# A change to a kernel

A Trainium2 kernel in raw Bass. Each change is traced through the code before it is run; then its result is given, and at the end why.

## The inputs

From the reference program:

~~~python
kernel_name = 'mk_adaln_d1_jaxref_r2_6effe8'
~~~

The reference program's inputs, by name, type and shape:

~~~text
L0_attn_x: float32 [4, 2048, 512]
L0_attn_W_qkv: float32 [512, 1536]
L0_attn_b_qkv: float32 [1536]
L0_attn_W_proj: float32 [512, 512]
L0_attn_b_proj: float32 [512]
L0_ffn_attn_mask: bool [2048, 2048]
L0_ffn_Wg: float32 [512, 16]
L0_ffn_Wq: float32 [16, 512, 64]
L0_ffn_bq: float32 [16, 64]
L0_ffn_Wkv: float32 [16, 512, 128]
L0_ffn_bkv: float32 [16, 128]
L0_ffn_Wo: float32 [16, 64, 512]
L0_ffn_bo: float32 [512]
L0_ffn_ln_g: float32 [512]
L0_ffn_ln_b: float32 [512]
L0_c: float32 [4, 512]
L0_wmod: float32 [512, 3072]
~~~

## The kernel

This version passes the check below. Parts that the changes do not touch are left out, as marked.

~~~python
from contextlib import ExitStack
import concourse.bass as bass
from concourse import mybir
ALU = mybir.AluOpType
ACT = mybir.ActivationFunctionType
AX = mybir.AxisListType
F32 = mybir.dt.float32
F16 = mybir.dt.float16
BF16 = mybir.dt.bfloat16
P = 128
EPS = 1e-5
W_SCALE = 64.0
M_SCALE = 256.0
# ... lines 14 to 20 stand in the diff
    H = C // HS
    HG = P // HS
    NG = H // HG
    KC = C // P
    NT = T // P
    QC = 512
    TPC = QC // P
    NC_ = T // QC
    GW = HG * 3 * HS
    R = 3 * HS
    RM = R + 2
    SCALE = float(HS) ** -0.5
    STEPS = [(cq, kt) for cq in range(NC_) for kt in range(TPC * (cq + 1))]
# ... lines 34 to 46 left out
            if stage in steps and at + steps[stage] == s:
                return cq
        return None
# ... lines 50 to 56 stand in the diff
        if g < 2:
            return {s: g * T0 + k for k, s in enumerate((2, 8, 16, 24, 30))}
        if g == (2 if last else 3):
# ... lines 60 to 95 left out
    w16_d = nc.dram_tensor("w_qkv_halves", (P, 2, KC, N_QKV), F16, kind="Internal").ap()
    with ExitStack() as ctx:
        def sb(name, shape, dt):
            return ctx.enter_context(nc.sbuf_tensor(name, shape, dt))
# ... lines 100 to 124 stand in the diff
        mpart = sb("mpart", [P, HG, NT, NC_], F32)
        nmax = sb("nmax", [P, HG * NT], F32)
        nm16 = sb("nm16", [P, 2, HG * NT], F16)
        mrow = sb("mrow", [P, P], F16)
        ident = sb("ident", [P, P], F32)
        ident16 = sb("ident16", [P, P], F16)
# ... lines 131 to 162 left out
        NBK = 3
        ps_scores = [ctx.enter_context(nc.psum_tensor(f"ps_scores{i}", [P, QC], F32)) for i in range(NBK)]
# ... lines 165 to 185 stand in the diff
        scores_done, exp_done, prob_used, pair_sum, pair_used = (
            sem(n) for n in ("scores_done", "exp_done", "prob_used", "pair_sum", "pair_used"))
        sums_left, recip_done, out_normed, out_hi, out_split, end_split = (
            sem(n) for n in ("sums_left", "recip_done", "out_normed", "out_hi", "out_split", "end_split"))
        tail_x_bias, tail_x1_sum, tail_stats1, tail_rstd1, tail_x1_shift, tail_stats2, tail_rstd2, tail_done = (
            sem(n) for n in ("tail_x_bias", "tail_x1_sum", "tail_stats1", "tail_rstd1", "tail_x1_shift",
# ... lines 192 to 194 left out
        def ring_base(b):
            return NS * HG if isinstance(b, int) and b == 0 else NS * HG + RING * b - NT
# ... lines 197 to 202 stand in the diff
            return body(B - 1, first=False, last=True)
        block = ctx.enter_context(nc.Block())
        @block.sync
        def _(sp):
            def load_x(b, t, to=None):
                if not isinstance(b, int):
                    sp.wait_ge(mod_st, 32)
                sp.dma_start(xs[:, t % 2, :] if to is None else to, x[b, t * P:(t + 1) * P, :]).then_inc(x_ld[t % 2], 16)
            def load_columns(b):
                with nc.allow_non_contiguous_dma(reason="a batch's columns of the modulation, 1024 words"):
# ... lines 213 to 222 stand in the diff
            sp.dma_start(stage_wqkv, w_qkv.rearrange("(k p) n -> p k n", p=P)).then_inc(w_ld, 16)
            sp.dma_start(stage_wproj, w_proj.rearrange("(k p) n -> p k n", p=P)).then_inc(w_ld, 16)
            sp.dma_start(stage_wmod, w_mod.rearrange("(k p) n -> p k n", p=P)).then_inc(wm_ld, 16)
            for t in range(2):
# ... lines 227 to 234 stand in the diff
            sp.dma_start(mod_d[:, 0:2, :], rows[:, 0:2, :]).then_inc(mod_st, 16)
            sp.wait_ge(mod_st, 16)
            load_columns(0)
            for t in range(2, NT):
                sp.wait_ge(head_norm, t - 1)
# ... lines 240 to 250 stand in the diff
                    sp.dma_start(qk[R + i:R + i + 1, par, 0, :, :].rearrange("p h (t q) -> p (h t) q", q=P),
                                 mrow[i * HG * NT:(i + 1) * HG * NT, :]).then_inc(max_dma, 16)
            def tail_loads(b, t, xs_use, count):
# ... lines 254 to 262 left out
                if t % 2 == 0:
# ... lines 264 to 266 left out
                    sp.dma_start(otin[:, t // 2 % 2], ot_d[b, :, :, :, t * P:(t + 2) * P]).then_inc(ot_ld[t // 2 % 2], 16)
                sp.wait_ge(xs_use, count)
                load_x(b, t)
            def store_out(b, t):
                sp.wait_ge(tail_done, NT * b + t + 1)
                sp.wait_ge(mod_st, 32)
                sp.dma_start(out[b, t * P:(t + 1) * P, :], tail_buffers(b, t)[2]).then_inc(out_dma[t % 2], 16)
            def end_attention(t):
                sp.wait_ge(tail_stats1, NT * (B - 1) + t - 2)
                sp.dma_start(otin[:, t // 2 % 2, 0:NG - 1], ot_d[B - 1, :, 0:NG - 1, :, t * P:(t + 2) * P]).then_inc(
# ... lines 277 to 285 stand in the diff
                        cq = leaving(s, "store", bool(own))
                        if cq == NC_ - 1 and g == 0 and not first:
                            store_ot(b - 1, NG - 1, cq)
# ... lines 289 to 317 left out
                            load_x(b + 1, t)
            def store_ot(b, g, cq):
# ... lines 320 to 325 stand in the diff
                store_out(B - 1, t)
            for i in range(2):
                sp.wait_ge(out_dma[i], 16 * B * NT // 2)
        @block.gpsimd
        def _(pool):
# ... lines 331 to 347 left out
            def inv_std(dst, src):
                pool.tensor_tensor(vare[:, 0, :], src[:, 1:2], eps_t[:], ALU.add)
                pool.drain()
                return pool.tensor_tensor(dst, vare[:, 0, :], neg_half[:], ALU.pow)
# ... lines 352 to 366 stand in the diff
                                   hT[:, 0, :, t * P:(t + 1) * P], ALU.subtract).then_inc(head_done, 1)
            def add_pair(G, j):
                s = PAIRS[j]
                for p in range(2):
                    pool.wait_ge(exp_done, HG * (NS * G + s + 1) + 2 * p + 2)
                    pool.wait_ge(pair_used, wait_value(NP * G + j))
                    pool.tensor_tensor(psum2[:, p], prob[:, s % 3, p], prob[:, (s + 1) % 3, p],
                                       ALU.add).then_inc(pair_sum, 1)
            def out_norm(G, cq):
                pool.wait_ge(recip_done, TPC * (NC_ * G + cq + 1))
                pool.tensor_tensor(osum[:], osum[:], dsum[:], ALU.mult).then_inc(out_normed, 1)
# ... lines 378 to 401 left out
            def tail_inverse1(b, t):
# ... lines 403 to 405 left out
                pool.tensor_tensor(x_, x1_, bc[:, 5, :], ALU.add).then_inc(tail_x1_shift, 1)
# ... lines 407 to 410 left out
            for t in range(NT + 1):
                if t < NT:
                    pool.drain()
# ... lines 414 to 422 stand in the diff
            pool.drain().then_inc(scale_rows, 1)
            def body(b, first, last):
                jobs = job_base(b)
                n = 0
                bank0 = ring_first(b)
                for g in range(NG):
# ... lines 429 to 436 stand in the diff
                    uses = {}
                    for s in range(NS):
                        if nxt:
# ... lines 440 to 445 left out
                        for stage in (0, 1, 3):
                            if s - 2 * stage in tail:
                                t = tail[s - 2 * stage]
                                job = jobs + t // 2 + (NT // 2 if t >= 2 * T0 and not last else 0)
# ... lines 450 to 476 left out
        def _(act):
# ... lines 478 to 481 left out
            act.activation(wp16[:, 0], stage_wproj, ACT.Copy, scale=W_SCALE).then_inc(w_hi, 1)
            act.wait_ge(col_ld, 32)
            act.wait_ge(wproj_split, 1)
            for t in range(NT):
# ... lines 486 to 488 left out
                for k in range(KC):
                    scaled = act.activation(x1[:, t % 2, k * P:(k + 1) * P], ring[t % NBK][:, k * P:(k + 1) * P],
                                            ACT.Identity, bias=colmod[:, 0, k:k + 1], scale=colmod[:, 1, k:k + 1])
                scaled.then_inc(turn_free, 1)
# ... lines 493 to 528 stand in the diff
                        for h in range(HG):
                            p = h // 2
                            act.wait_ge(scores_done, HG * S + h + 1)
                            act.wait_ge(prob_used, wait_value(S - 2 if s >= 3 else NS * G))
                            if s < 3:
                                act.wait_ge(pair_sum, wait_value(2 * NP * G))
                            elif nxt and (s - 3 in PAIRS or s - 4 in PAIRS):
                                j = PAIRS.index(s - 3 if s - 3 in PAIRS else s - 4)
# ... lines 537 to 544 stand in the diff
                        out = leaving(s, "leave", bool(own))
                        if out is not None:
# ... lines 547 to 551 left out
            def head_high(b, t):
                act.wait_ge(head_scaled, NT * (b - 1) + t + 1)
                act.copy(hT[:, 0, :, t * P:(t + 1) * P],
                         x1[:, t % 2, :].rearrange("p (k q) -> p k q", k=KC)).then_inc(head_hi, 1)
# ... lines 556 to 567 left out
        def _(dve):
# ... lines 569 to 627 left out
            def head_evac(b, t, use, n):
                if t == 0:
                    dve.wait_ge(col_ld, 32 * (b + 1))
                    for i in range(2):
                        dve.wait_ge(out_dma[i], wait_value(16 * (NT // 2 * (b - 2) + T0)))
                dve.wait_ge(head_done, wait_value(NT * b + t - 1))
                dve.wait_ge(ring_full, use + 1)
                h32 = x1[:, t % 2, :].rearrange("p (k q) -> p k q", k=KC)
                src = ring[n % NBK][:, :].rearrange("p (k q) -> p k q", k=KC)
                for k in range(KC):
                    normed = dve.tensor_scalar(h32[:, k, :], src[:, k, :], colmod[:, 1, k:k + 1], colmod[:, 0, k:k + 1],
# ... lines 639 to 680 stand in the diff
                dve.wait_ge(ring_full, use + 1)
                dve.tensor_reduce(mpart[:, h, qt, kc:kc + 1], ring[n % NBK][:, 0:w], AX.X, ALU.max).then_inc(ring_free, 1)
            def maxima(G):
                dve.drain()
                dve.wait_ge(max_turned, wait_value(G))
                dve.tensor_reduce(nmax[:], mpart[:].rearrange("p h t k -> p (h t) k"), AX.X, ALU.max, negate=True)
                dve.drain()
                dve.tensor_scalar(nm16[:, 0, :], nmax[:], 1.0 / M_SCALE, None, ALU.mult)
                dve.drain()
                dve.scalar_tensor_tensor(nm16[:, 1, :], nmax[:], 1.0 / M_SCALE, nm16[:, 0, :], ALU.mult,
                                         ALU.subtract).then_inc(max_split, 1)
# ... lines 692 to 751 left out
            def tail_third(b, t):
# ... lines 753 to 758 left out
                dve.scalar_tensor_tensor(x1_, wk_, rstd2[:, i, :], x_, ALU.mult, ALU.add).then_inc(tail_done, 1)
            for t in range(2, NT):
# ... lines 761 to 768 stand in the diff
            maxima(0)
            def body(b, first, last):
                jobs = job_base(b)
                base = ring_base(b)
                n = 0
                bank0 = ring_first(b)
                for g in range(NG):
# ... lines 776 to 782 stand in the diff
                        units = plan[s] if nxt else []
                        for u, h in units[:2]:
                            unit_max(h, u, base + n, bank0 + n)
# ... lines 786 to 839 left out
        def _(pe):
# ... lines 841 to 843 left out
            for j in range(6):
                for k in range(KC):
                    mm = pe.matmul(mod_banks[j][0:B, :], cT[:, k, :], stage_wmod[:, k, j * C:(j + 1) * C],
                                   start=(k == 0), stop=(k == KC - 1))
                mm.then_inc(mod_mm, 1)
            def head_turn(b, t, use, n):
                pe.wait_ge(head_norm, NT * b + t + 1)
                pe.wait_ge(ring_free, wait_value(use - NBK + 1))
                for k in range(KC):
                    mm = pe.transpose(ring[n % NBK][:, k * P:(k + 1) * P], wk[:, t % 2, k * P:(k + 1) * P], ident[:])
                mm.then_inc(ring_full, 1)
            def turn_maxima(G):
# ... lines 856 to 898 stand in the diff
            def proj(b, t, use, n):
                if t == 0:
                    pe.wait_ge(wproj_split, 1)
                pe.wait_ge(ot_ld[t // 2 % 2], 16 * (NT // 4 * b + t // 4 + 1))
                pe.wait_ge(ring_free, use - NBK + 1)
                q = t % 2 * P
                i = 0
                for a, w in ((0, 0), (0, 1), (1, 0)):
                    for k in range(NG):
# ... lines 908 to 913 left out
                        mm = pe.matmul(ring[n % NBK][:, :], att, wp16[:, w, k, :],
# ... lines 915 to 917 left out
            def scores(G, par, s, h):
# ... lines 919 to 921 left out
                diag = kt >= TPC * cq
                k = HG * s + h
                pe.wait_ge(exp_done, wait_value(HG * NS * G + (k - NBK + 1 if k >= NBK else 0)))
                mm = pe.matmul(ps_scores[k % NBK][:, 0:w], qk[0:RM, par, 1, h, kt * P:(kt + 1) * P],
                               qk[0:RM, par, 0, h, cq * QC + q0:(cq + 1) * QC], start=True, stop=not diag)
                if diag:
                    mm = pe.matmul(ps_scores[k % NBK][:, 0:P], identb[:], mask_kq[:], start=False, stop=True)
                mm.then_inc(scores_done, 1)
            def values(G, par, s, paired):
# ... lines 931 to 935 left out
                for h in range(HG):
                    mm = pe.matmul(ps_out[h * HS:(h + 1) * HS, q0:QC], v32[:, par, kt, h * HS:(h + 1) * HS],
# ... lines 938 to 941 left out
            def denominators(G, s, paired):
                cq, kt = STEPS[s]
                if s - 2 in PAIRS and paired:
                    j = PAIRS.index(s - 2)
                    for h in range(HG):
                        if h % 2 == 0:
                            pe.wait_ge(pair_sum, 2 * (NP * G + j) + h // 2 + 1)
                        mm = pe.matmul(ps_den[h * HS:(h + 1) * HS, :], ones[:], psum2[:, h // 2, h % 2, :],
                                       start=kt == 2, stop=False)
                    mm.then_inc(pair_used, 1)
                if kt >= TPC * cq or not paired:
                    q0 = P * max(kt - TPC * cq, 0)
                    for h in range(HG):
                        mm = pe.matmul(ps_den[h * HS:(h + 1) * HS, q0:QC], ones[:],
                                       prob[:, s % 3, h // 2, h % 2, 0:QC - q0], start=kt == 0,
                                       stop=kt == TPC * (cq + 1) - 1)
                    mm.then_inc(prob_used, 1)
            for t in range(NT):
                pe.wait_ge(head_norm, t + 1)
                if t >= NBK:
                    pe.wait_ge(turn_free, t - NBK + 1)
                for k in range(KC):
# ... lines 964 to 976 stand in the diff
                bank0 = ring_first(b)
                for g in range(NG):
                    G = NG * b + g
                    par = g % 2
                    nxt = not (last and g == NG - 1)
# ... lines 982 to 992 stand in the diff
                        pe.wait_ge(scale_rows, 1)
                    tail, head, own = tail_at(g, first, last), head_at(g, last), own_at(g, last)
# ... lines 995 to 1017 stand in the diff
                            n += 1
                        if s in head:
                            head_turn(b + 1, head[s], base + n, bank0 + n)
                            n += 1
                return n + bank0
            n = batches(body)
            for t in range(NT - TPC, NT):
                proj(B - 1, t, ring_base(B - 1) + n - ring_first(B - 1), n)
# ... lines 1026 to 1041 stand in the diff
    from concourse import mybir as _mybir
# ... lines 1043 to 1050 stand in the diff
        args.append(nc.dram_tensor(f"in_{name}_dram", a.shape, _mybir.dt.from_np(a.dtype), kind="ExternalInput").ap())
    out = nc.dram_tensor("out_0_dram", inputs["L0_attn_x"].shape, _mybir.dt.float32, kind="ExternalOutput").ap()
    adaln_block_kernel(nc, *args, out)
    r = _run(nc, [arrays], core_ids=[0])
    return r.results[0]["out_0_dram"]
~~~

## The check

Each version is built for the chip and then run in the instruction-level simulator with its race detector on. The run must end, and the outputs must be finite and agree with the reference within bounds. A version can fail by a data race, a semaphore race, a deadlock, NaN or inf, wrong values, a read of memory that it has not written, or a refusal by the build. The simulator fills memory that was never written with NaN and refuses most reads of bytes that still belong to an earlier tile.

## Change 1, to the kernel above

~~~diff
--- before.py
+++ after.py
@@ -14,7 +14,7 @@
 MASKED = -1e30
 def wait_value(count):
     return max(count, 0) if isinstance(count, int) else count
-def adaln_block_kernel(nc, x, w_qkv, b_qkv, w_proj, b_proj, ln_g, ln_b, c, w_mod, rope_cos, rope_sin, out):
+def adaln_block_kernel(nc, x, w_qkv, b_qkv, w_proj, b_proj, ln_g, ln_b, c, w_mod, b_cols, rope, out):
     B, T, C = x.shape
     N_QKV = w_qkv.shape[1]
     HS = 32
@@ -50,7 +50,6 @@
     T0 = (NT - NT // 3 - 1) // 2
     HEAD_AT = {6 + 2 * k: k for k in range(NT)}
     OWN_AT = {start + 2 * k: TPC * cq + k for cq, start in enumerate((12, 20, 31)) for k in range(TPC)}
-    LATE_TURNS = {(0, 1): NT - 3, (0, 3): NT - 2, (1, 1): NT - 1}
     def tail_at(g, first, last):
         if first:
             return {}
@@ -100,25 +99,23 @@
         def sem(name):
             return ctx.enter_context(nc.semaphore(name))
         hT = sb("hT", [P, 2, KC, T], F16)
-        wg = sb("wg", [P, 2, 2, KC, GW], F16)
+        wg = sb("wg", [P, 2, KC, GW], F16)
         wp16 = sb("wp16", [P, 2, KC, C], F16)
         qk = sb("qk", [P, 2, 2, HG, T], F16)
         v32 = sb("v32", [P, 2, NT, HG * HS], F32)
         prob = sb("prob", [P, 3, 2, 2, QC], F32)
         psum2 = sb("psum2", [P, 2, 2, QC], F32)
         bc = sb("bc", [P, 6, C], F32)
-        bg = sb("bg", [P, 2, GW], F32)
-        cos_sb = sb("cos_sb", [P, NT, HS // 2], F32)
-        sin_sb = sb("sin_sb", [P, NT, HS], F32)
+        bv = sb("bv", [P, HG * HS], F32)
+        bqk = sb("bqk", [P, NG * 2], F32)
+        turn = sb("turn", [P, 2, 2, QC], F32)
         xs = sb("xs", [P, 2, C], F32)
         wk = sb("wk", [P, 2, C], F32)
         x1 = sb("x1", [P, 2, C], F32)
         otin = sb("otin", [P, 2, NG, 2, 2 * P], F16)
-        qk32 = sb("qk32", [P, 3, 2 * HG, HS], F32)
-        ropeA = sb("ropeA", [P, 2, 2 * HG, HS], F32)
-        ropeB = sb("ropeB", [P, 2 * HG, HS], F32)
-        ropeR = qk32[:].rearrange("p s (h two) n -> p s h two n", two=2)
-        qk16 = sb("qk16", [P, 3, HG, 2 * R], F16)
+        xr = sb("xr", [P, 2, QC], F32)
+        xw = sb("xw", [P, 2, QC], F32)
+        half = sb("half", [P, 2, 2, QC], F16)
         osum = sb("osum", [P, QC], F32)
         dsum = sb("dsum", [P, QC], F32)
         ot16 = sb("ot16", [P, 2, QC], F16)
@@ -165,21 +162,21 @@
         ps_out = ctx.enter_context(nc.psum_tensor("ps_out", [P, QC], F32))
         ps_den = ctx.enter_context(nc.psum_tensor("ps_den", [P, QC], F32))
         ring = [ctx.enter_context(nc.psum_tensor(f"ring{i}", [P, QC], F32)) for i in range(NBK)]
-        SHIFT = -NT % NBK
         mod_banks = ps_scores + [ps_out, ps_den, ring[2]]
-        ps_tr = [bank[:].bitcast(F16) for bank in (ps_out, ps_den)]
         c_ld, w_ld, wm_ld, row_ld, rope_ld = (sem(n) for n in ("c_ld", "w_ld", "wm_ld", "row_ld", "rope_ld"))
         w_hi, wqkv_split, wproj_split, w_st = (sem(n) for n in ("w_hi", "wqkv_split", "wproj_split", "w_st"))
         consts, silu_e, silu_done, mod_mm, mod_row, mod_st, scale_rows = (
             sem(n) for n in ("consts", "silu_e", "silu_done", "mod_mm", "mod_row", "mod_st", "scale_rows"))
         turn_done, turn_free = sem("turn_done"), sem("turn_free")
         col_ld, bc_ld, ot_dma = (sem(n) for n in ("col_ld", "bc_ld", "ot_dma"))
-        x_ld, ot_ld, out_dma, wg_ld = ([sem(f"{n}{i}") for i in range(2)]
-                                       for n in ("x_ld", "ot_ld", "out_dma", "wg_ld"))
+        x_ld, ot_ld, out_dma = ([sem(f"{n}{i}") for i in range(2)] for n in ("x_ld", "ot_ld", "out_dma"))
+        wg_ld = sem("wg_ld")
         head_stat, head_rstd, head_norm, head_scaled, head_hi, head_done = (
             sem(n) for n in ("head_stat", "head_rstd", "head_norm", "head_scaled", "head_hi", "head_done"))
-        qkv_mm, qkv_evac, rope_a, rope_r, hi2_done, lo_done, qk_tr, tr_evac = (
-            sem(n) for n in ("qkv_mm", "qkv_evac", "rope_a", "rope_r", "hi2_done", "lo_done", "qk_tr", "tr_evac"))
+        qk_mm, v_mm, x_evac, v_evac, sin_done, turned, hi_done, lo_done = (
+            sem(n) for n in ("qk_mm", "v_mm", "x_evac", "v_evac", "sin_done", "turned", "hi_done", "lo_done"))
+        swap_dma, turn_ld = ([sem(f"{n}{i}") for i in range(2)] for n in ("swap_dma", "turn_ld"))
+        stack_dma = [sem(f"stack_dma{i}") for i in range(2)]
         ring_full, ring_free = sem("ring_full"), sem("ring_free")
         max_split, max_turned, max_rows, max_dma = (
             sem(n) for n in ("max_split", "max_turned", "max_rows", "max_dma"))
@@ -197,6 +194,9 @@
         def ring_first(b):
             return ring_base(b if isinstance(b, int) and b == 0 else 1) % NBK
         assert RING % NBK == 0
+        assert NC_ == 4 and NBK == 3
+        def job(G, c, kind):
+            return 2 * (NC_ * G + c) + kind
         def batches(body):
             for b in range(B - 1):
                 body(b, first=b == 0, last=False)
@@ -213,10 +213,10 @@
                     for i in range(2):
                         sp.dma_start(colmod[:, i, :], mod_d[b, i, :].rearrange("(k p) -> p k", p=P)).then_inc(col_ld, 16)
             def load_group(g):
-                sp.dma_start(wg[:, g % 2].rearrange("p a k n -> p (a k) n"), w16_d[:, :, :, g * GW:(g + 1) * GW].rearrange(
-                    "p a k n -> p (a k) n")).then_inc(wg_ld[g % 2], 16)
-                sp.dma_start(bg[:, g % 2, :], b_qkv[g * GW:(g + 1) * GW].rearrange("(a n) -> a n", a=1).to_broadcast(
-                    [P, GW])).then_inc(wg_ld[g % 2], 16)
+                sp.dma_start(wg[:].rearrange("p a k n -> p (a k) n"), w16_d[:, :, :, g * GW:(g + 1) * GW].rearrange(
+                    "p a k n -> p (a k) n")).then_inc(wg_ld, 16)
+                sp.dma_start(bv[:], b_qkv[g * GW + 2 * P:(g + 1) * GW].rearrange("(a n) -> a n", a=1).to_broadcast(
+                    [P, P])).then_inc(wg_ld, 16)
             with nc.allow_non_contiguous_dma(reason="c transposed, 2048 words"):
                 for k in range(KC):
                     sp.dma_start(cT[:, k, :], c[:, k * P:(k + 1) * P].rearrange("b p -> p b")).then_inc(c_ld, 16)
@@ -227,8 +227,7 @@
                 sp.dma_start(xs[:, t, :], x[0, t * P:(t + 1) * P, :]).then_inc(x_ld[t], 16)
             for i, row in enumerate((b_proj, ln_g, ln_b)):
                 sp.dma_start(prow[:, i, :], row.rearrange("(a n) -> a n", a=1).to_broadcast([B, C])).then_inc(row_ld, 16)
-            sp.dma_start(cos_sb[:], rope_cos.rearrange("(t p) n -> p t n", p=P)).then_inc(rope_ld, 16)
-            sp.dma_start(sin_sb[:], rope_sin.rearrange("(t p) n -> p t n", p=P)).then_inc(rope_ld, 16)
+            sp.dma_start(bqk[:], b_cols).then_inc(rope_ld, 16)
             sp.wait_ge(wqkv_split, 1)
             sp.dma_start(w16_d, stage_w16).then_inc(w_st, 16)
             sp.wait_ge(mod_row, 1)
@@ -240,11 +239,39 @@
                 load_x(0, t)
                 if t == 3:
                     sp.wait_ge(w_st, 16)
-                    for g in range(2):
-                        load_group(g)
+                    load_group(0)
                     sp.wait_ge(mod_row, 2)
                     sp.dma_start(mod_d[:, 2:8, :], rows[:, 2:8, :]).then_inc(mod_st, 16)
             sp.wait_ge(mod_st, 32)
+            def load_turn(S):
+                if S >= 2:
+                    sp.wait_ge(turned, 2 * (S - 1))
+                c = S % NC_
+                sp.dma_start(turn[:, S % 2], rope[:, :, c * QC:(c + 1) * QC]).then_inc(turn_ld[S % 2], 16)
+            def swap_partners(G, c, kind):
+                j = job(G, c, kind)
+                sp.wait_ge(x_evac, j + 1)
+                for lo in (0, P // 2):
+                    hi = P // 2 - lo
+                    sp.dma_start(xw[lo:lo + P // 2, j % 2, :], xr[hi:hi + P // 2, j % 2, :]).then_inc(swap_dma[j % 2], 16)
+            def stack_halves(G, c, kind):
+                j = job(G, c, kind)
+                sp.wait_ge(lo_done, j + 1)
+                for r, a in enumerate((0, 0, 1) if kind == 0 else (0, 1, 0)):
+                    sp.dma_start(qk[r * HS:(r + 1) * HS, G % 2, kind, :, c * QC:(c + 1) * QC],
+                                 half[:, kind, a, :]).then_inc(stack_dma[kind], 16)
+            def qkv(G, before):
+                for c in range(NC_):
+                    swap_partners(G, c, 0)
+                    if c > 0:
+                        stack_halves(G, c - 1, 1)
+                    if G < NG * B - 1 or c < NC_ - 1:
+                        load_turn(NC_ * G + c + 1)
+                    swap_partners(G, c, 1)
+                    if c == 0 and before is not None:
+                        maxima_rows(before, before % 2)
+                    stack_halves(G, c, 0)
+                stack_halves(G, NC_ - 1, 1)
             def maxima_rows(G, par):
                 sp.wait_ge(max_rows, G + 1)
                 for i in range(2):
@@ -277,9 +304,12 @@
                     ot_ld[t // 2 % 2], 16)
             def body(b, first, last):
                 for g in range(NG):
-                    maxima_rows(NG * b + g, g % 2)
+                    if last and g == NG - 1:
+                        maxima_rows(NG * b + g, g % 2)
+                    else:
+                        qkv(NG * b + g + 1, NG * b + g)
                     if not (last and g >= NG - 2):
-                        sp.wait_ge(qkv_evac, NT * (NG * b + g + 1))
+                        sp.wait_ge(v_evac, NC_ * (NG * b + g + 2))
                         load_group((g + 2) % NG)
                     tail, head, own = tail_at(g, first, last), head_at(g, last), own_at(g, last)
                     for s in range(NS):
@@ -320,6 +350,9 @@
                 sp.wait_ge(out_split, NC_ * (NG * b + g) + cq + 1)
                 sp.wait_ge(mod_st, 32)
                 sp.dma_start(ot_d[b, :, g, :, cq * QC:(cq + 1) * QC], ot16[:]).then_inc(ot_dma, 16)
+            load_turn(0)
+            qkv(0, None)
+            load_group(1)
             batches(body)
             end_attention(NT - 2)
             for t in range(NT - TPC, NT):
@@ -352,15 +385,12 @@
             def head_tile(b, t):
                 pool.wait_ge(head_stat, NT * b + t + 1)
                 inv_std(rstd[:, t % 2, :], mv[:, t % 2, :]).then_inc(head_rstd, 1)
-            def rope_tile(G, t):
-                N = NT * G + t
-                pool.wait_ge(qkv_evac, N + 1)
-                pool.wait_ge(rope_r, wait_value(N - 1))
-                pool.tensor_tensor(
-                    ropeA[:, t % 2].rearrange("p n (m two) -> p n m two", two=2),
-                    qk32[:, t % 3].rearrange("p n (m two) -> p n m two", two=2),
-                    cos_sb[:, t:t + 1, :].rearrange("p o (m one) -> p o m one", one=1).to_broadcast(
-                        [P, 2 * HG, HS // 2, 2]), ALU.mult).then_inc(rope_a, 1)
+            def sines(G, c, kind):
+                j = job(G, c, kind)
+                S = NC_ * G + c
+                pool.wait_ge(turn_ld[S % 2], 16 * (S // 2 + 1))
+                pool.wait_ge(swap_dma[j % 2], 32 * (j // 2 + 1))
+                pool.tensor_tensor(xw[:, j % 2, :], xw[:, j % 2, :], turn[:, S % 2, 1, :], ALU.mult).then_inc(sin_done, 1)
             def head_low(b, t):
                 pool.wait_ge(head_hi, NT * b + t + 1)
                 pool.tensor_tensor(hT[:, 1, :, t * P:(t + 1) * P], x1[:, t % 2, :].rearrange("p (k q) -> p k q", k=KC),
@@ -414,9 +444,9 @@
                     head_tile(0, t)
                 if t >= 1:
                     head_low(0, t - 1)
-            pool.wait_ge(rope_ld, 32)
-            for t in range(NT):
-                rope_tile(0, t)
+            for c in range(NC_):
+                for kind in range(2):
+                    sines(0, c, kind)
             for par in range(2):
                 pool.drain()
                 pool.memset(qk[R:RM, par, 1, :, :], M_SCALE)
@@ -429,8 +459,9 @@
                     G = NG * b + g
                     nxt = not (last and g == NG - 1)
                     if nxt:
-                        for t in range(NT):
-                            rope_tile(G + 1, t)
+                        for c in range(NC_):
+                            for kind in range(2):
+                                sines(G + 1, c, kind)
                     pool.drain()
                     tail, head, own = tail_at(g, first, last), head_at(g, last), own_at(g, last)
                     plan = unit_plan(tail, head)
@@ -493,36 +524,41 @@
                 act.drain()
                 act.copy(hT[:, 0, :, t * P:(t + 1) * P],
                          x1[:, t % 2, :].rearrange("p (k q) -> p k q", k=KC)).then_inc(head_hi, 1)
-            def second_hi(G, t):
-                N = NT * G + t
-                act.wait_ge(rope_r, N + 1)
-                act.wait_ge(qk_tr, wait_value(N - 2))
-                act.copy(qk16[:, t % 3, :, HS:2 * HS], ropeR[:, t % 3, :, 0, :])
-                act.copy(qk16[:, t % 3, :, R + 2 * HS:R + 3 * HS], ropeR[:, t % 3, :, 1, :]).then_inc(hi2_done, 1)
-            def transposed(G, par, t):
-                act.wait_ge(qk_tr, NT * G + t + 1)
-                act.copy(qk[0:R, par, :, :, t * P:(t + 1) * P].rearrange("p two h q -> p (two h) q"),
-                         ps_tr[t % 2][0:R, :].rearrange("p (n q) -> p n q", q=P)).then_inc(tr_evac, 1)
-            def qkv(G, par):
-                for t in range(NT):
-                    if t < NT:
-                        second_hi(G, t)
-                    if t >= 3:
-                        transposed(G, par, t - 3)
+            def leave_qk(G, g, c, kind):
+                j = job(G, c, kind)
+                act.wait_ge(qk_mm, j + 1)
+                act.wait_ge(lo_done, wait_value(j - 1))
+                act.activation(xr[:, j % 2, :], ps_scores[kind][:, :], ACT.Identity, bias=bqk[:, 2 * g + kind:2 * g + kind + 1],
+                               scale=1.0 / W_SCALE).then_inc(x_evac, 1)
+            def high(G, c, kind):
+                j = job(G, c, kind)
+                act.wait_ge(turned, j + 1)
+                act.wait_ge(stack_dma[kind], 48 * (NC_ * G + c))
+                act.copy(half[:, kind, 0, :], xr[:, j % 2, :]).then_inc(hi_done, 1)
+            def qkv(G, g, before):
+                for c in range(NC_):
+                    leave_qk(G, g, c, 0)
+                    if c > 0:
+                        high(G, c - 1, 1)
+                    leave_qk(G, g, c, 1)
+                    if c == 0 and before is not None:
+                        maxima(before)
+                    high(G, c, 0)
+                high(G, NC_ - 1, 1)
             def maxima(G):
                 act.wait_ge(max_turned, G + 1)
                 act.wait_ge(max_dma, 32 * G)
                 act.copy(mrow[:], ring[0][:, 0:P // 2].bitcast(F16)).then_inc(max_rows, 1)
-            qkv(0, 0)
-            for t in range(NT - 3, NT):
-                transposed(0, 0, t)
+            act.wait_ge(rope_ld, 16)
+            qkv(0, 0, None)
             def body(b, first, last):
                 for g in range(NG):
                     G = NG * b + g
-                    maxima(G)
-                    if not (last and g == NG - 1):
-                        qkv(G + 1, (g + 1) % 2)
                     nxt = not (last and g == NG - 1)
+                    if nxt:
+                        qkv(G + 1, (g + 1) % NG, G)
+                    else:
+                        maxima(G)
                     for s, (cq, kt) in enumerate(STEPS):
                         w = QC - P * max(kt - TPC * cq, 0)
                         S = NS * G + s
@@ -537,8 +573,6 @@
                                 act.wait_ge(pair_sum, 2 * (NP * G + j) + p + 1)
                             act.activation(prob[:, s % 3, p, h % 2, 0:w], ps_scores[(HG * s + h) % NBK][:, 0:w], ACT.Exp,
                                            scale=SCALE).then_inc(exp_done, 1)
-                            if (s, h) in LATE_TURNS and not (last and g == NG - 1):
-                                transposed(G + 1, (g + 1) % 2, LATE_TURNS[s, h])
                         if s - 1 in head_at(g, last):
                             head_high(b + 1, head_at(g, last)[s - 1])
                         own = own_at(g, last)
@@ -639,42 +673,36 @@
                                                ALU.mult, ALU.add)
                 normed.then_inc(ring_free, 1)
                 dve.drain().then_inc(head_scaled, 1)
-            def qkv(G, g, par):
-                for t in range(NT + 2):
-                    N = NT * G + t
-                    if t < NT:
-                        dve.wait_ge(qkv_mm, N + 1)
-                        dve.wait_ge(hi2_done, wait_value(N if t == 0 else N - 1))
-                        src = ps_scores[(t + SHIFT) % NBK][:, 0:GW].rearrange("p (h n) -> p h n", h=HG)
-                        bias = bg[:, par, :].rearrange("p (h n) -> p h n", h=HG)
-                        dve.scalar_tensor_tensor(qk32[:, t % 3].rearrange("p (h two) n -> p h (two n)", h=HG),
-                                                 src[:, :, 0:2 * HS], 1.0 / W_SCALE, bias[:, :, 0:2 * HS],
-                                                 ALU.mult, ALU.add)
-                        dve.scalar_tensor_tensor(v32[:, par, t, :].rearrange("p (h n) -> p h n", h=HG),
-                                                 src[:, :, 2 * HS:3 * HS], 1.0 / W_SCALE, bias[:, :, 2 * HS:3 * HS],
-                                                 ALU.mult, ALU.add).then_inc(qkv_evac, 1)
-                    if 1 <= t <= NT:
-                        dve.wait_ge(rope_a, N)
-                        dve.tensor_tensor(ropeR[:, (t - 1) % 3].rearrange("p h two n -> p (h two) n"),
-                                          ropeA[:, (t - 1) % 2], ropeB[:], ALU.add).then_inc(rope_r, 1)
-                    if t >= 2:
-                        u = (t - 2) % 3
-                        dve.tensor_tensor(qk16[:, u, :, 2 * HS:3 * HS], ropeR[:, u, :, 0, :], qk16[:, u, :, 0:HS],
-                                          ALU.subtract)
-                        dve.tensor_tensor(qk16[:, u, :, R + HS:R + 2 * HS], ropeR[:, u, :, 1, :],
-                                          qk16[:, u, :, R:R + HS], ALU.subtract).then_inc(lo_done, 1)
-                    dve.drain()
-                    if t < NT:
-                        swapped = qk32[:, t % 3].rearrange("p n (m two) -> p n m two", two=2)[:, :, :, ::-1]
-                        dve.tensor_tensor(ropeB[:].rearrange("p n (m two) -> p n m two", two=2), swapped,
-                                          sin_sb[:, t:t + 1, :].rearrange("p o (m two) -> p o m two", two=2).to_broadcast(
-                                              [P, 2 * HG, HS // 2, 2]), ALU.mult)
-                    if 1 <= t <= NT:
-                        u = (t - 1) % 3
-                        dve.wait_ge(qk_tr, wait_value(N - 3))
-                        dve.tensor_copy(qk16[:, u, :, :].rearrange("p h (two r) -> p h two r", two=2)[:, :, :, 0:HS],
-                                        ropeR[:, u])
-                    dve.drain()
+            def cosines(G, c, kind):
+                j = job(G, c, kind)
+                S = NC_ * G + c
+                dve.wait_ge(turn_ld[S % 2], 16 * (S // 2 + 1))
+                dve.wait_ge(swap_dma[j % 2], 32 * (j // 2 + 1))
+                dve.tensor_tensor(xr[:, j % 2, :], xr[:, j % 2, :], turn[:, S % 2, 0, :], ALU.mult)
+            def turned_sum(G, c, kind):
+                j = job(G, c, kind)
+                dve.drain()
+                dve.wait_ge(sin_done, j + 1)
+                dve.tensor_tensor(xr[:, j % 2, :], xr[:, j % 2, :], xw[:, j % 2, :], ALU.add).then_inc(turned, 1)
+            def low(G, c, kind):
+                j = job(G, c, kind)
+                dve.wait_ge(hi_done, j + 1)
+                dve.tensor_tensor(half[:, kind, 1, :], xr[:, j % 2, :], half[:, kind, 0, :], ALU.subtract).then_inc(lo_done, 1)
+            def leave_v(G, c):
+                dve.wait_ge(v_mm, NC_ * G + c + 1)
+                bias = bv[:].rearrange("p (o n) -> p o n", o=1).to_broadcast([P, TPC, P])
+                dve.scalar_tensor_tensor(v32[:, G % 2, TPC * c:TPC * (c + 1), :],
+                                         ps_scores[2][:].rearrange("p (t n) -> p t n", t=TPC), 1.0 / W_SCALE, bias,
+                                         ALU.mult, ALU.add).then_inc(v_evac, 1)
+            def qkv(G):
+                for c in range(NC_):
+                    cosines(G, c, 0)
+                    turned_sum(G, c, 0)
+                    cosines(G, c, 1)
+                    low(G, c, 0)
+                    turned_sum(G, c, 1)
+                    leave_v(G, c)
+                    low(G, c, 1)
             def unit_max(h, u, use, n):
                 qt, kc = UNITS[u]
                 w = min(QC, P * (qt + 1) - QC * kc)
@@ -761,8 +789,7 @@
                 head_stats(0, t, t // 2)
                 dve.wait_ge(turn_done, t - 1)
                 head_normed(0, t)
-            dve.wait_ge(rope_ld, 32)
-            qkv(0, 0, 0)
+            qkv(0)
             for u in range(NS):
                 for h in range(HG):
                     unit_max(h, u, HG * u + h, HG * u + h)
@@ -776,7 +803,7 @@
                     G = NG * b + g
                     nxt = not (last and g == NG - 1)
                     if nxt:
-                        qkv(G + 1, (g + 1) % NG, (g + 1) % 2)
+                        qkv(G + 1)
                     tail, head, own = tail_at(g, first, last), head_at(g, last), own_at(g, last)
                     plan = unit_plan(tail, head)
                     for s in range(NS):
@@ -856,43 +883,45 @@
                 pe.wait_ge(max_split, G + 1)
                 pe.transpose(ring[0][:, 0:P // 2].bitcast(F16), nm16[:].rearrange("p a n -> p (a n)"),
                              ident16[:]).then_inc(max_turned, 1)
-            def qkv(G, g, before, loads):
-                pe.wait_ge(wg_ld[g % 2], loads)
-                if before is not None:
-                    pe.wait_ge(sums_left, NC_ * (before - 1) + NC_)
-                for t in range(NT):
-                    qkv_tile(G, g, t)
-                    if t == 1 and before is not None:
+            def qkv(G, before):
+                pe.wait_ge(wg_ld, 32 * (G + 1))
+                for c in range(NC_):
+                    for kind in range(2):
+                        qk_job(G, c, kind)
+                    if c == 0 and before is not None:
                         turn_maxima(before)
-                    if t >= 3:
-                        turn_tile(G, t - 3)
-            def qkv_tile(G, g, t):
-                pe.wait_ge(qkv_evac, wait_value(NT * G + t - NBK + 1))
+                    v_job(G, c)
+            def qk_job(G, c, kind):
+                if c > 0:
+                    pe.wait_ge(x_evac, job(G, c - 1, kind) + 1)
                 i = 0
                 for a, w in ((0, 0), (0, 1), (1, 0)):
                     for k in range(KC):
-                        mm = pe.matmul(ps_scores[(t + SHIFT) % NBK][:, 0:GW], hT[:, a, k, t * P:(t + 1) * P],
-                                       wg[:, g % 2, w, k, :], start=(i == 0), stop=(i == 3 * KC - 1))
+                        mm = pe.matmul(ps_scores[kind][:, :], wg[:, w, k, kind * P:(kind + 1) * P],
+                                       hT[:, a, k, c * QC:(c + 1) * QC], start=(i == 0), stop=(i == 3 * KC - 1))
                         i += 1
-                mm.then_inc(qkv_mm, 1)
-            def turn_tile(G, t):
-                N = NT * G + t
-                pe.wait_ge(lo_done, N + 1)
-                pe.wait_ge(hi2_done, N + 1)
-                pe.wait_ge(tr_evac, wait_value(N - 1))
-                for two in range(2):
-                    for h in range(HG):
-                        o = (two * HG + h) * P
-                        mm = pe.transpose(ps_tr[t % 2][0:R, o:o + P], qk16[:, t % 3, h, two * R:(two + 1) * R],
-                                          ident16[:])
-                mm.then_inc(qk_tr, 1)
-            def unit_scores(h, u, par, use, n):
+                mm.then_inc(qk_mm, 1)
+            def v_job(G, c):
+                if c > 0:
+                    pe.wait_ge(v_evac, NC_ * G + c)
+                for t in range(TPC * c, TPC * (c + 1)):
+                    i = 0
+                    for a, w in ((0, 0), (0, 1), (1, 0)):
+                        for k in range(KC):
+                            mm = pe.matmul(ps_scores[2][:, (t % TPC) * P:(t % TPC + 1) * P], hT[:, a, k, t * P:(t + 1) * P],
+                                           wg[:, w, k, 2 * P:3 * P], start=(i == 0), stop=(i == 3 * KC - 1))
+                            i += 1
+                mm.then_inc(v_mm, 1)
+            def unit_scores(G, h, u, use, n):
                 qt, kc = UNITS[u]
                 w = min(QC, P * (qt + 1) - QC * kc)
                 diag = kc == qt // TPC
+                if kc == 0 and h == 0 and qt % TPC == 0:
+                    for kind in range(2):
+                        pe.wait_ge(stack_dma[kind], 48 * (NC_ * G + qt // TPC + 1))
                 pe.wait_ge(ring_free, wait_value(use - NBK + 1))
-                mm = pe.matmul(ring[n % NBK][:, 0:w], qk[0:R, par, 0, h, qt * P:(qt + 1) * P],
-                               qk[0:R, par, 1, h, kc * QC:kc * QC + w], start=True, stop=not diag)
+                mm = pe.matmul(ring[n % NBK][:, 0:w], qk[0:R, G % 2, 0, h, qt * P:(qt + 1) * P],
+                               qk[0:R, G % 2, 1, h, kc * QC:kc * QC + w], start=True, stop=not diag)
                 if diag:
                     mm = pe.matmul(ring[n % NBK][:, w - P:w], identb[:], mask_qk[:], start=False, stop=True)
                 mm.then_inc(ring_full, 1)
@@ -964,13 +993,10 @@
                     mm = pe.transpose(ring[t % NBK][:, k * P:(k + 1) * P], wk[:, t % 2, k * P:(k + 1) * P], ident[:])
                 mm.then_inc(turn_done, 1)
             pe.wait_ge(head_done, NT)
-            qkv(0, 0, None, 32)
-            for t in range(NT - 3, NT):
-                turn_tile(0, t)
-            pe.wait_ge(tr_evac, NT)
+            qkv(0, None)
             for u in range(NS):
                 for h in range(HG):
-                    unit_scores(h, u, 0, HG * u + h, HG * u + h)
+                    unit_scores(0, h, u, HG * u + h, HG * u + h)
             def body(b, first, last):
                 base = ring_base(b)
                 n = 0
@@ -982,11 +1008,9 @@
                     if nxt:
                         if g == NG - 1:
                             pe.wait_ge(head_done, NT * (b + 2))
-                        qkv(G + 1, (g + 1) % NG, G, 32 * (NG // 2 * b + (g + 1) // 2 + 1))
-                        first_evac = NT * (G + 2) - NBK
+                        qkv(G + 1, G)
                     else:
                         turn_maxima(G)
-                        first_evac = None
                     pe.wait_ge(max_rows, G + 1)
                     pe.wait_ge(max_dma, 32 * (G + 1))
                     if g == 0:
@@ -995,23 +1019,20 @@
                     plan = unit_plan(tail, head)
                     for s in range(NS + 1):
                         units = plan[s] if s < NS and nxt else []
-                        late = s == 1 and nxt
                         for place in range(5):
                             if place < 4 and s < NS:
-                                if s == 0 and place < NBK and first_evac is not None:
-                                    pe.wait_ge(qkv_evac, first_evac + place + 1)
+                                if s == 0 and place < 2 and nxt:
+                                    pe.wait_ge(x_evac, job(G + 1, NC_ - 1, place) + 1)
+                                if s == 0 and place == 2 and nxt:
+                                    pe.wait_ge(v_evac, NC_ * (G + 2))
                                 scores(G, par, s, place)
-                            if (s, place) in LATE_TURNS and nxt:
-                                turn_tile(G + 1, LATE_TURNS[s, place])
-                            if place == 4 and late:
-                                pe.wait_ge(tr_evac, NT * (G + 2))
-                            if place == (4 if late else 3 if s > 1 and STEPS[s - 1][1] == 0 else 2) and s > 0:
+                            if place == (3 if s > 1 and STEPS[s - 1][1] == 0 else 2) and s > 0:
                                 values(G, par, s - 1, nxt)
-                            if place == (4 if late else 3) and s > 0:
+                            if place == 3 and s > 0:
                                 denominators(G, s - 1, nxt)
                             if place < len(units):
                                 u, h = units[place]
-                                unit_scores(h, u, 1 - par, base + n, bank0 + n)
+                                unit_scores(G + 1, h, u, base + n, bank0 + n)
                                 n += 1
                         if s in tail or s in own:
                             proj(b if s in own else b - 1, own[s] if s in own else tail[s], base + n, bank0 + n)
@@ -1026,16 +1047,22 @@
                 n += 1
 _INS = ["L0_attn_x", "L0_attn_W_qkv", "L0_attn_b_qkv", "L0_attn_W_proj", "L0_attn_b_proj", "L0_ffn_ln_g",
         "L0_ffn_ln_b", "L0_c", "L0_wmod"]
-def rope_tables(T, HS):
+def rope_tables(T, HS, HG):
     import numpy as np
     pos = np.arange(T, dtype=np.float32)[:, None]
     i = np.arange(1, HS // 2 + 1, dtype=np.float32)[None]
     theta = np.float32(1.0) / np.float32(10000.0) ** (np.float32(2.0) * (i - np.float32(1.0)) / np.float32(HS))
-    ang = pos * theta
-    cos = np.cos(ang)
-    sin = np.repeat(np.sin(ang), 2, axis=1)
-    sin[:, 0::2] *= -1
-    return cos.astype(np.float32), sin.astype(np.float32)
+    ang = (pos * theta).T
+    cos, sin = (np.repeat(f(ang), HG, axis=0) for f in (np.cos, np.sin))
+    return np.stack([np.concatenate([cos, cos]), np.concatenate([-sin, sin])], axis=1).astype(np.float32)
+def by_kind(a, NG, HG, HS):
+    import numpy as np
+    lead = a.shape[:-1]
+    heads = a.reshape(lead + (NG, HG, 3, HS)).swapaxes(-3, -2)
+    turned = heads[..., 0:2, :, :].reshape(lead + (NG, 2, HG, HS // 2, 2))
+    turned = np.moveaxis(turned, (-3, -2, -1), (-1, -2, -3)).reshape(lead + (NG, 2, HG * HS))
+    plain = heads[..., 2:3, :, :].reshape(lead + (NG, 1, HG * HS))
+    return np.concatenate([turned, plain], axis=-2).reshape(a.shape)
 def kernel(**inputs):
     import numpy as _np
     import concourse.bacc as _bacc
@@ -1043,8 +1070,12 @@
     from concourse.bass_utils import run_bass_kernel_spmd as _run
     nc = _bacc.Bacc("TRN2", target_bir_lowering=False, num_devices=1, dynamic_dma_scratch_size=1024)
     arrays, args = {}, []
-    tables = rope_tables(inputs["L0_attn_x"].shape[1], 32)
-    named = [(name, inputs[name]) for name in _INS] + [("rope_cos", tables[0]), ("rope_sin", tables[1])]
+    given = {name: _np.asarray(inputs[name]) for name in _INS}
+    for name in ("L0_attn_W_qkv", "L0_attn_b_qkv"):
+        given[name] = by_kind(given[name], 4, 4, 32)
+    columns = given["L0_attn_b_qkv"].reshape(4, 3, 128)[:, 0:2].transpose(2, 0, 1).reshape(128, 8)
+    named = [(name, given[name]) for name in _INS] + [
+        ("b_columns", columns), ("rope", rope_tables(inputs["L0_attn_x"].shape[1], 32, 4))]
     for name, value in named:
         a = _np.ascontiguousarray(value)
         arrays[f"in_{name}_dram"] = a
~~~

### Trace

1. Hunks in order.
- Signature: `rope_cos, rope_sin` become `b_cols, rope`. `LATE_TURNS` goes.
- SBUF: `wg` loses its double buffer. `bg, cos_sb, sin_sb, qk32, ropeA, ropeB, qk16` go; `bv, bqk, turn, xr, xw, half` come.
- PSUM and semaphores: `SHIFT`, `ps_tr` and the old QKV counters go; `qk_mm, v_mm, x_evac, v_evac, sin_done, turned, hi_done, lo_done, swap_dma, turn_ld, stack_dma` come; `wg_ld` is single.
- `job(G,c,kind)` is added.
- SP: `load_group`, `load_turn`, `swap_partners`, `stack_halves`, `qkv`.
- Pool: `sines`. ACT: `leave_qk, high, qkv`. DVE: `cosines, turned_sum, low, leave_v, qkv`.
- PE: `qk_job`, `v_job`, waits in `unit_scores`, start-of-body waits; `sums_left` and `tr_evac` waits go.
- Host: `rope_tables`, `by_kind`, `b_columns`.

2. Space. With C=512 and T=2048 (NG=4, KC=4, NT=16), the removed bytes per partition are 6144 (`wg`) + 3072 + 1024 + 2048 + 3072 + 2048 + 1024 + 4608 = 23040. Added are 512 + 32 + 8192 + 4096 + 4096 + 4096 = 21024. SBUF use shrinks. PSUM stays at 8 banks.

3. Host layout. `by_kind` turns (NG,2,HG,16,2) into (NG,2,pair,16,HG), so the row is pair*64 + m*4 + h. `rope_tables` repeats each angle HG times and stacks `[cos,cos]` with `[-sin,sin]`: row m*4+h of the first half gives x_e·cos − x_o·sin, the second x_o·cos + x_e·sin. The swap moves rows 64..127 onto 0..63 and back, which matches. Bias column `2*g+kind` matches `reshape(4,3,128)[:,0:2].transpose(2,0,1)`. V stays head-major, as `v32` expects.

4. Does `stack_halves` scramble heads? The source is 128 partitions × 512 and the destination is 32 partitions × 4 heads × 512. Flat order gives source row n*4+h to partition n, head h. Neither side steps partitions in a later dim, which the Trainium skill's DMA page warns mis-addresses; each side keeps its partitions in dim 0. Unequal shapes of equal count also occur in the max rows copy, `(h t) q` on one partition from 64 partitions of `mrow`. Rows are q: hi, hi, lo and k: hi, lo, hi, giving hi·hi + hi·lo + lo·hi as the old `qk16` did.

5. `xr` reuse. j = 2(4G+c)+kind, so j%2 = kind. `leave_qk` waits `lo_done` ≥ j−1, so jobs 0..j−2 are finished with `xr`. The swap of j−2 had landed, because `cosines` waited `32*(j//2+1)`. `cosines` overwrites `xr` only after both swaps. `turned_sum` drains the DVE before reading the product and waits `sin_done`. `low` comes after `hi_done`, which follows `turned`. For `xw`, the next swap waits `x_evac`, which is behind `low`, behind `turned_sum`.

6. `turn`: `load_turn(S)` waits `turned` ≥ 2(S−1), both jobs of chunk S−2. S=0 and 1 need none; S=4 waits 6. `turned` is behind the DVE cosine read and the Pool sine read. `turn_ld[S%2]` reaches 16(S//2+1) only from that load and earlier ones. The last group skips its final load.

7. `half` and `stack_dma`: `high` waits 48(4G+c), so three DMAs of the previous chunk landed before the next trio can be issued. Can PE's wait of 48 for chunk 0 be met by chunk 1's increments? No: chunk 1's trio sits behind `lo_done`, behind `high`, behind the full 48.

8. Deadlock, c=0, with `before`. PE: q, k, `turn_maxima`, v. ACT: leave q, leave k, maxima, high q. SP: swap q, load_turn (turned ≥ 8G, already met), swap k, `maxima_rows`, stack q. DVE: cos q, sum q, cos k, low q, sum k, `leave_v`, low k. `low k` needs `high(0,1)`, which ACT issues after `leave_qk(1,0)`; that needs `lo_done` ≥ 2·4G+1 (low q) and PE's `qk_job(1,0)`, behind v_job(0) and `x_evac` of q. No cycle. For c=1, `leave_qk(1,1)` needs low k of c=0, and its `high` is earlier on ACT. The last `high(G,3,1)` stands after the loop.

9. `load_group(1)` follows `qkv(0, None)` with no `v_evac` wait. Does it overwrite `wg` or `bv` while they are read? The last SP wait there is `lo_done` ≥ 8, from `low(0,3,1)`, which DVE issues after `leave_v(0,3)`; that waited `v_mm` ≥ 4, after all PE reads of `wg`. The Trainium skill calls the VectorE queue strict FIFO, so `bv` has been read as well. Later loads wait `v_evac` ≥ 4(G+2). PE's 32(G+1) matches the loads.

10. `ps_scores`. `qk_job` and `v_job` wait nothing at c=0. For group 1 the banks were last used by `qkv(0)`: the unit waits `stack_dma` ≥ 192 cover `x_evac`, and `low(0,3,1)` is behind `leave_v(0,3)`. For later groups the exps must be done; `values` of the last step reads `prob`, though its waits are left out. At s=0, places 0, 1, 2 wait `x_evac` of (3,0), (3,1) and `v_evac`, banks 0, 1, 2 in turn. The four V groups in one bank run one after another, so `start` clears bits of finished sums only and leaves their data.

11. Removed `sums_left` wait. Does `values` now overwrite an unread `ps_out`? The wait lines of `values` are left out. In the old code the last group ran only `turn_maxima` with no `sums_left` wait, and chunks within a group need such a wait too, so that order could not rest on `qkv` alone. Nothing printed contradicts it.

12. `qk` and `v32`. Stack writes for G+1 hit the parity last read by scores(G−1); they are behind `qk_mm` of a later PE instruction, and matmuls complete in program order. Scores of G follow the unit waits up to chunk 3 of the previous body. This needs each chunk's (qt%4==0, kc=0, h=0) unit to come first; the `UNITS` list is left out, and the group 0 loop over u then h fits. Values of group 0 see `v32` through `stack_dma` ≥ 192.

13. Operand rules. Pool touches SBUF only; `leave_v` has one PSUM input; SBUF pairs start at partition 0. `bqk` is covered by `rope_ld` 16 on ACT. `mod_banks` users are finished before `head_done` NT, as x loads from t=4 follow `mod_row` 2.

14. SP now feeds the projections, so its previous body must end first. The printed stages `s - 2*stage` finish by s=36 in that body, and the old order already held scores on SP's `maxima_rows`.

15. Weighing: every new buffer has a closed reuse. The riskiest access is `load_group(1)` onto `wg`/`bv`, closed by `sp.wait_ge(lo_done, j + 1)` in the last `stack_halves`. What remains is in unprinted lines (`values`, `UNITS`, staging views). The forecast is that the version passes.

Verdict before the run: it passes the check (chance of passing: 80 in 100).

### Result

The version passed the check. It also gave the right result on a Trainium2 chip.

## Why change 1 passed

A near version was refused by the build:

~~~text
AssertionError: ran out of SBUF while allocating tensor ot16 (dt.float16[128, 2, 512]); need 2048B, have 1856B (base=227488, top=229344)
  line 1083, in kernel: adaln_block_kernel(nc, *args, out)
  line 121, in adaln_block_kernel: ot16 = sb("ot16", [P, 2, QC], F16)
  line 98, in sb: return ctx.enter_context(nc.sbuf_tensor(name, shape, dt))
~~~

From that version to this one (the hunks that bear on the fault; 12 others are left out):

~~~diff
--- before.py
+++ after.py
@@ -100,5 +100,5 @@
             return ctx.enter_context(nc.semaphore(name))
         hT = sb("hT", [P, 2, KC, T], F16)
-        wg = sb("wg", [P, 2, 2, KC, GW], F16)
+        wg = sb("wg", [P, 2, KC, GW], F16)
         wp16 = sb("wp16", [P, 2, KC, C], F16)
         qk = sb("qk", [P, 2, 2, HG, T], F16)
@@ -107,5 +107,5 @@
         psum2 = sb("psum2", [P, 2, 2, QC], F32)
         bc = sb("bc", [P, 6, C], F32)
-        bv = sb("bv", [P, 2, HG * HS], F32)
+        bv = sb("bv", [P, HG * HS], F32)
         bqk = sb("bqk", [P, NG * 2], F32)
         turn = sb("turn", [P, 2, 2, QC], F32)
@@ -214,8 +214,8 @@
                         sp.dma_start(colmod[:, i, :], mod_d[b, i, :].rearrange("(k p) -> p k", p=P)).then_inc(col_ld, 16)
             def load_group(g):
-                sp.dma_start(wg[:, g % 2].rearrange("p a k n -> p (a k) n"), w16_d[:, :, :, g * GW:(g + 1) * GW].rearrange(
-                    "p a k n -> p (a k) n")).then_inc(wg_ld[g % 2], 16)
-                sp.dma_start(bv[:, g % 2, :], b_qkv[g * GW + 2 * P:(g + 1) * GW].rearrange("(a n) -> a n", a=1).to_broadcast(
-                    [P, P])).then_inc(wg_ld[g % 2], 16)
+                sp.dma_start(wg[:].rearrange("p a k n -> p (a k) n"), w16_d[:, :, :, g * GW:(g + 1) * GW].rearrange(
+                    "p a k n -> p (a k) n")).then_inc(wg_ld, 16)
+                sp.dma_start(bv[:], b_qkv[g * GW + 2 * P:(g + 1) * GW].rearrange("(a n) -> a n", a=1).to_broadcast(
+                    [P, P])).then_inc(wg_ld, 16)
             with nc.allow_non_contiguous_dma(reason="c transposed, 2048 words"):
                 for k in range(KC):
@@ -240,6 +240,5 @@
                 if t == 3:
                     sp.wait_ge(w_st, 16)
-                    for g in range(2):
-                        load_group(g)
+                    load_group(0)
                     sp.wait_ge(mod_row, 2)
                     sp.dma_start(mod_d[:, 2:8, :], rows[:, 2:8, :]).then_inc(mod_st, 16)
@@ -311,5 +310,5 @@
                         qkv(NG * b + g + 1, NG * b + g)
                     if not (last and g >= NG - 2):
-                        sp.wait_ge(v_evac, NC_ * (NG * b + g + 1))
+                        sp.wait_ge(v_evac, NC_ * (NG * b + g + 2))
                         load_group((g + 2) % NG)
                     tail, head, own = tail_at(g, first, last), head_at(g, last), own_at(g, last)
@@ -354,4 +353,5 @@
             load_turn(0)
             qkv(0, None)
+            load_group(1)
             batches(body)
             end_attention(NT - 2)
~~~

The resource that ran out is SBUF. The near version kept `wg` as `[P, 2, 2, KC, GW]`, 12288 bytes per partition, and `bv` as `[P, 2, HG * HS]`, 1024 bytes. The allocator stopped at `ot16`: need 2048B, have 1856B, so 192 bytes short there. That the allocations must fit is the rule, and it comes from the message.

This version declares `wg = sb("wg", [P, 2, KC, GW], F16)` and `bv = sb("bv", [P, HG * HS], F32)`, 6144 and 512 bytes. Both stand before `ot16`, so the 6656 bytes saved turn 1856 free bytes into 8512.

One buffer makes reuse the next risk: the following group's weights land where the matmuls have just read. `load_group(1)` therefore moved behind `qkv(0, None)`. The last stack there waits `lo_done` 8, from the DVE `low` issued after `leave_v(0, 3)`, which waited `v_mm` 4. In the body `sp.wait_ge(v_evac, NC_ * (NG * b + g + 2))` asks for the evacuation of group G+1, whose weights are being replaced; the near version's count asked only for group G. SP has by then also passed the stacks of `qkv(G + 1, ...)`. This version without that higher count was not run.

The trace in hindsight. The forecast was right. Step 2 decided the space question: 23040 bytes removed and 21024 added recount correctly, a net fall of 2016. With the near version's `wg` and `bv` the same sum grows by 4640. Step 9 closed the reuse of the single buffer, with `lo_done` 8 and `v_mm` 4 correct.



Step 10 leans on left-out waits of `values` for later groups, step 11 on the same for the removed `sums_left` wait, step 12 on the left-out `UNITS` order, and step 14 on Pool stages whose later-group table is left out. The pass settles these for the simulated run; none is shown by a printed line.

To carry over. When a rewrite adds staging tensors and halves a double buffer to make room, sum the bytes per partition on both sides. Then check that each reload of the single buffer follows the last read of the group it replaces, not of the group before.
